# A change to a kernel

A Trainium2 kernel in raw Bass. Each change is traced through the code before it is run; then its result is given, and at the end why.

## The inputs

From the reference program:

~~~python
kernel_name = 'mk_decoder_preln_d2_seqx_r4_004f61'
~~~

The reference program's inputs, by name, type and shape:

~~~text
x: float32 [32, 100, 256]
ctx_768: float32 [32, 361, 192]
mask_BxS2_bk0: bool [32, 361]
mask_1x1xSxS2_bk0: bool [1, 1, 100, 361]
L0_attn_w_qkv: float32 [256, 768]
L0_attn_w_proj: float32 [256, 256]
L0_xattn_ln_x_g: float32 [192]
L0_xattn_ln_x_b: float32 [192]
L0_xattn_ln_l_g: float32 [256]
L0_xattn_ln_l_b: float32 [256]
L0_xattn_qn_g: float32 [64]
L0_xattn_kn_g: float32 [64]
L0_xattn_Wq: float32 [256, 256]
L0_xattn_Wkv: float32 [512, 192]
L0_xattn_Wlkv: float32 [512, 256]
L0_xattn_Wo: float32 [256, 256]
L0_xattn_bo: float32 [256]
L0_ffn_in_proj_w: float32 [768, 256]
L0_ffn_in_proj_b: float32 [768]
L0_ffn_out_proj_w: float32 [256, 256]
L0_ffn_out_proj_b: float32 [256]
L0_ffn_gate_w: float32 [8, 256]
L0_ffn_gate_b: float32 [8]
L0_ffn_expert_w: float32 [8, 256, 256]
L0_ffn_expert_b: float32 [8, 256]
L0_ffn_ln1_w: float32 [256]
L0_ffn_ln1_b: float32 [256]
L0_ffn_ln2_w: float32 [256]
L0_ffn_ln2_b: float32 [256]
L1_attn_wq: float32 [256, 256]
L1_attn_bq: float32 [256]
L1_attn_wk: float32 [256, 256]
L1_attn_bk: float32 [256]
L1_attn_wv: float32 [256, 256]
L1_attn_bv: float32 [256]
L1_attn_wo: float32 [256, 256]
L1_attn_bo: float32 [256]
L1_attn_w1: float32 [16, 256]
L1_attn_b1: float32 [256]
L1_attn_w2: float32 [256, 16]
L1_attn_b2: float32 [16]
L1_attn_hadamard: float32 [8, 8]
L1_attn_rot: float32 [16, 8, 3]
L1_xattn_ln_gamma: float32 [256]
L1_xattn_ln_beta: float32 [256]
L1_xattn_Wq: float32 [256, 1024]
L1_xattn_Wkv: float32 [192, 2048]
L1_xattn_Wo: float32 [1024, 256]
L1_xattn_bo: float32 [256]
L1_ffn_shared_w1: float32 [1024, 256]
L1_ffn_shared_w2: float32 [256, 1024]
L1_ffn_experts_w1: float32 [8, 1024, 256]
L1_ffn_experts_w2: float32 [8, 256, 1024]
L1_ffn_gate_w: float32 [8, 256]
~~~

## The kernel

This version passes the check below. Parts that the changes do not touch are left out, as marked.

~~~python
from contextlib import ExitStack
import numpy as np
import concourse.bass as bass
from concourse import mybir
ALU = mybir.AluOpType
ACT = mybir.ActivationFunctionType
AX = mybir.AxisListType
F32 = mybir.dt.float32
BF16 = mybir.dt.bfloat16
U8 = mybir.dt.uint8
I32 = mybir.dt.int32
B, S, D = 32, 100, 256
P = 128
DC = D // P
CTX, CD = 361, 192
NH, HD = 16, 16
ROWS = 32
RG = P // ROWS
XH, XD = 4, 64
WH, WD = 16, 64
WI = WH * WD
WM = WI // P
NE = 8
HID = 4 * D
HM = HID // P
LANES = 2
PAIRS = B // LANES
BANK = 512
BANKS = 8 // LANES
MASKED = -1e30
CTX_TILES = [(0, P), (P, P), (2 * P, CTX - 2 * P)]
NT = len(CTX_TILES)
CTX_CHUNKS = [(0, P), (P, CD - P)]
QT = NH // RG
# ... lines 35 to 37 left out
def head_at(r, e, c):
    return 2 * RG * c + 2 * r + e
def semaphores(nc, ctx, phase, names):
    return Fields(**{n: ctx.enter_context(nc.semaphore(f"{phase}_{n}")) for n in names.split()})
def buffers(nc, ctx, phase, **shapes):
    return Fields(**{n: ctx.enter_context(nc.sbuf_tensor(f"{phase}_{n}", s, F32)) for n, s in shapes.items()})
def lanes_of(eng, pair):
    return [(lane, eng.snap(pair * LANES + lane), eng.snap(pair * LANES + lane + 1)) for lane in range(LANES)]
# ... lines 46 to 49 left out
def norm_stats(nc, dve, m, lanes, rows):
    for lane, b, n in lanes:
        nc.vector.bn_stats(m.stats[:, lane, :], rows(lane, b)).then_inc(m.done.stats, 1)
    dve.wait_ge(m.done.stats, lanes[-1][2])
    nc.vector.memset(m.hold[:, :], 0.0)
    for lane, b, n in lanes:
        nc.vector.bn_aggr(m.meanvar[:, lane, :], m.stats[:, lane, :]).then_inc(m.done.meanvar, 1)
# ... lines 57 to 64 left out
def turn(nc, g, out, rows, chunks):
    for c in range(chunks):
        last = nc.tensor.transpose(out[:, c * S:(c + 1) * S], rows[:, c * P:(c + 1) * P], g.ident[0:S, 0:S])
    return last
# ... lines 69 to 76 left out
        m1 = norm_of(nc, ctx, name + "_ln")
# ... lines 78 to 86 left out
        bank = lambda lane, k: g.psum[:, lane * BANKS + k, :]
        banks = lambda lane, a, b: g.psum[:, lane * BANKS + a:lane * BANKS + b, :]
# ... lines 89 to 366 left out
    for lane, b, n in lanes:
# ... lines 368 to 372 left out
    for lane, b, n in lanes:
        dve.wait_ge(z.cmp, n)
        nc.vector.tensor_tensor(u.equal[:, lane, :, :], u.equal[:, lane, :, :], g.before[:, :, :], ALU.mult).then_inc(z.ties, 1)
    for lane, b, n in lanes:
        dve.wait_ge(z.ties, n)
        nc.vector.tensor_tensor(u.above[:, lane, :, :], u.above[:, lane, :, :], u.equal[:, lane, :, :], ALU.add).then_inc(z.behind, 1)
    for lane, b, n in lanes:
        dve.wait_ge(z.behind, n)
        nc.vector.reduce_sum(u.rank[:, lane, :], u.above[:, lane, :, :], AX.X).then_inc(z.rank, 1)
def normed_cross_phase(nc, g, w, ctx_in):
    KT = NT + 1
    KEYS = NT * P + S
    PAD = (CTX, NT * P)
    width = [P] * NT + [S]
    with ExitStack() as ctx:
# ... lines 388 to 400 left out
        t.heads, t.headsT = t.y, t.qT
        bias = ctx.enter_context(nc.sbuf_tensor("cross_bias", [B, KEYS], BF16))
        pick = ctx.enter_context(nc.sbuf_tensor("cross_pick", [B, LANES, S], BF16))
        m1, m2 = norm_of(nc, ctx, "cross_ln"), norm_of(nc, ctx, "cross_ln_l")
        bank = lambda lane, k: g.psum[:, lane * BANKS + k, :]
        banks = lambda lane, a, b: g.psum[:, lane * BANKS + a:lane * BANKS + b, :]
# ... lines 407 to 555 left out
        def _(dve):
# ... lines 557 to 562 left out
            with dve.Fori(0, PAIRS) as pair:
# ... lines 564 to 629 left out
                for lane, b, n in lanes:
                    dve.wait_ge(s.rowsum, n)
                    o = bank(lane, 0)[0:S, 0:XH * (XD + 1)].rearrange("s (h d) -> s h d", d=XD + 1)
                    nc.vector.tensor_tensor(t.heads[:, lane, :].rearrange("s (h d) -> s h d", d=XD), o[:, :, 0:XD],
                                            t.rowsum[:, lane, :].unsqueeze(2).broadcast_to([S, XH, XD]), ALU.mult).then_inc(s.heads, 1)
                for lane, b, n in lanes:
                    dve.wait_ge(s.proj_ready, n)
                    nc.vector.tensor_tensor(g.x[:, b, :], g.x[:, b, :], bank(lane, 2)[0:S, 0:D], ALU.add)
TWO_PI_HI = float(np.float32(6.28125))
# ... lines 639 to 664 stand in the diff
            nc.gpsimd.memset(t.sin[:, :, :], 0.0).then_inc(s.filled, 1)
            with pool.Fori(0, PAIRS) as pair:
                for lane, b, n in lanes_of(pool, pair):
                    norm_root(nc, pool, g, m1, lane, n)
# ... lines 669 to 741 stand in the diff
            act.wait_ge(s.angle, 1)
            nc.scalar.activation(t.sin[:, 0:NQ // 2, :], t.angle[:, :, :], ACT.Sin).then_inc(s.sine, 1)
# ... lines 744 to 770 stand in the diff
            nc.vector.tensor_scalar(t.turns[:, :, :], w.rot[:, :, :], 0.25 / np.pi, None, ALU.mult).then_inc(s.turns, 1)
            dve.wait_ge(s.turns, 1)
            nc.vector.tensor_copy(whole[:, :, :], t.turns[:, :, :]).then_inc(s.whole_i, 1)
            dve.wait_ge(s.whole_i, 1)
            nc.vector.tensor_copy(t.turns[:, :, :], whole[:, :, :]).then_inc(s.whole, 1)
            nc.vector.tensor_scalar(t.near[:, :, :], w.rot[:, :, :], 0.5, None, ALU.mult).then_inc(s.whole, 1)
            dve.wait_ge(s.whole, 2)
            nc.vector.scalar_tensor_tensor(t.near[:, :, :], t.turns[:, :, :], -TWO_PI_HI, t.near[:, :, :], ALU.mult, ALU.add).then_inc(s.near, 1)
            dve.wait_ge(s.near, 1)
            nc.vector.scalar_tensor_tensor(t.near[:, :, :], t.turns[:, :, :], -TWO_PI_LO, t.near[:, :, :], ALU.mult, ALU.add).then_inc(s.near, 1)
            dve.wait_ge(s.near, 2)
            nc.vector.tensor_scalar(t.angle[:, :, :], t.near[:, :, :], PI_BELOW, -PI_BELOW, ALU.min, ALU.max).then_inc(s.angle, 1)
            dve.wait_ge(s.angle, 1)
            nc.vector.scalar_tensor_tensor(t.size[:, :, :], t.angle[:, :, :], -1.0, t.angle[:, :, :], ALU.mult, ALU.max).then_inc(s.size, 1)
            dve.wait_ge(s.size, 1)
            nc.vector.tensor_scalar(t.size[:, :, :], t.size[:, :, :], -1.0, float(np.pi / 2), ALU.mult, ALU.add).then_inc(s.size, 1)
            for e in range(2):
# ... lines 788 to 862 stand in the diff
KM = WM
MADE = [("k", 0), ("k", 1), ("k", 2), ("k", 3), ("y", 0), ("k", 4), ("k", 5), ("k", 6), ("k", 7), ("q", 0), ("q", 1)] + [
    ("v", 2 * j + half) for j in range(len(WIDE_TILES)) for half in range(2)]
# ... lines 866 to 868 left out
def wide_cross_phase(nc, g, w, ctxT_in):
    TMAX = WIDE_TILES[0][1]
    with ExitStack() as ctx:
# ... lines 872 to 879 left out
        bias = ctx.enter_context(nc.sbuf_tensor("wide_bias", [S, CTX], BF16))
        m1 = norm_of(nc, ctx, "wide_ln")
        scores = lambda i: g.psum[0:S, i % 2 * ITEM:(i % 2 + 1) * ITEM, 0:CTX]
        turned, out_bank, make_bank = lambda j: g.psum[:, 4 + j, :], g.psum[:, 6, :], g.psum[:, 7, :]
# ... lines 884 to 894 left out
        FIRST = (0, 0, 1, 1)
# ... lines 896 to 913 left out
        def _(pe):
# ... lines 915 to 918 left out
            def make(batch, u):
                lane, b, n, pairs = batch
# ... lines 921 to 943 left out
            def score(batch, i):
                lane, b, n, pairs = batch
# ... lines 946 to 950 left out
                for j in range(ITEM):
                    h = i * ITEM + j
                    rows = slice(WD * (h % 2), WD * (h % 2 + 1))
                    last = nc.tensor.matmul(scores(i)[:, j, :], t.qT[rows, lane, h // 2, :], t.kT[rows, lane, h // 2, :], start=False, stop=True)
                last.then_inc(a[i].scores_ready, 1)
            def heads_out(batch, i):
                lane, b, n, pairs = batch
# ... lines 958 to 1016 left out
        def keep(eng, copy, scaled, batch, u):
            lane, b, n, pairs = batch
            kind, i = MADE[u]
            eng.wait_ge(made[u], n)
            if kind == "y":
                for c in range(DC):
                    last = nc.scalar.activation(t.yT[:, lane, c, :], make_bank[:, c * S:(c + 1) * S], ACT.Identity,
                                                bias=w.ln[:, DC + c:DC + c + 1], scale=w.ln[:, c:c + 1])
# ... lines 1025 to 1028 left out
            else:
                kw, heads = WIDE_TILES[i // 2][1], slice(i % 2 * WH // 2, (i % 2 + 1) * WH // 2)
# ... lines 1031 to 1033 left out
        def _(act):
# ... lines 1035 to 1044 left out
            def run(batch, after):
                lane, b, n, pairs = batch
                for i in range(ITEMS):
                    end = i == ITEMS - 1
                    if not end:
                        weigh(batch, i + 1)
                    elif after:
                        weigh(after, 0)
                    if 2 * i < BETWEEN:
                        keep_by_act(after, 2 * i)
                    elif end:
                        keep_by_act(after, BETWEEN)
                    act.wait_ge(a[i].turned_ready, n)
                    nc.scalar.copy(t.probsT[:, i % 2, 0, :], turned(0)[0:TMAX, 0:NT * S]).then_inc(a[i].probsT_act, 1)
                    if 2 * i < BETWEEN:
                        keep_by_act(after, 2 * i + 1)
                    elif end:
                        keep_by_act(after, BETWEEN + 1)
                keep_by_act(after, BETWEEN + 2)
                act.wait_ge(s.headsT_ready, n)
                nc.scalar.copy(t.headsT[:, lane, 0:4, :], four(turned(0))).then_inc(s.headsT_act, 1)
                keep_by_act(after, BETWEEN + 3)
                keep_by_act(after, BETWEEN + 4)
# ... lines 1068 to 1072 left out
        def _(dve):
# ... lines 1074 to 1086 left out
            def stats(batch):
                norm_stats(nc, dve, m1, [batch[0:3]], lambda lane, b: g.x[:, b, :])
            def apply(batch):
                lane, b, n, pairs = batch
                norm_apply(nc, dve, m1, lane, n, t.y[:, lane, :], g.x[:, b, :], s.y)
# ... lines 1092 to 1094 left out
            def divide(batch, i):
                lane, b, n, pairs = batch
# ... lines 1097 to 1101 left out
            def run(batch, after):
                lane, b, n, pairs = batch
                if after:
                    stats(after)
                for i in range(ITEMS):
                    end = i == ITEMS - 1
                    if not end:
# ... lines 1109 to 1115 stand in the diff
                    elif end:
                        keep_by_dve(after, BETWEEN)
                    dve.wait_ge(a[i].turned_ready, n)
                    nc.vector.tensor_copy(t.probsT[:, i % 2, 1, :], turned(1)[0:TMAX, 0:NT * S]).then_inc(a[i].probsT_dve, 1)
                    if i > 0:
                        divide(batch, i - 1)
                    if 2 * i < BETWEEN:
                        keep_by_dve(after, 2 * i + 1)
                    elif end:
                        keep_by_dve(after, BETWEEN + 1)
                divide(batch, ITEMS - 1)
                keep_by_dve(after, BETWEEN + 2)
                dve.wait_ge(s.headsT_ready, n)
                nc.vector.tensor_copy(t.headsT[:, lane, 4:8, :], four(turned(1))).then_inc(s.headsT_dve, 1)
                keep_by_dve(after, BETWEEN + 3)
                dve.wait_ge(s.proj_ready, n)
                nc.vector.scalar_tensor_tensor(g.x[:, b, :], out_bank[0:S, 0:D], t.any[:, :], g.x[:, b, :], ALU.mult, ALU.add).then_inc(s.added, 1)
                keep_by_dve(after, BETWEEN + 4)
# ... lines 1134 to 1142 left out
UT = UNIT * S
UNITS = B // UNIT
def gate_phase(nc, g, w, f):
    with ExitStack() as ctx:
# ... lines 1147 to 1150 left out
        m1 = norm_of(nc, ctx, "gate_ln")
        bank = lambda lane, k: g.psum[:, lane * BANKS + k, :]
# ... lines 1153 to 1222 left out
def experts_phase(nc, g, w, f, w1_in, w2_in):
    with ExitStack() as ctx:
# ... lines 1225 to 1229 left out
        out_ready, scaled, added = (s.out_ready0, s.out_ready1), (s.scaled0, s.scaled1), (s.added0, s.added1)
# ... lines 1231 to 1282 left out
        def _(pool):
            with pool.Fori(0, EXPERTS // RING) as turn_:
                for k in range(RING):
                    with pool.Fori(0, UPAIRS) as pair:
                        for lane, unit, n in units(pool, turn_, k, pair):
                            for c in range(DC):
                                pool.wait_ge(scaled[c], pool.snap(n + 1))
                                part = f.sum[:, c, bass.ds(unit * UT, UT)]
# ... lines 1291 to 1313 left out
        bank = lambda lane, k: g.psum[:, lane * BANKS + k, :]
# ... lines 1315 to 1350 left out
def decoder(nc, i, out):
    with ExitStack() as ctx:
# ... lines 1353 to 1355 left out
                            before=sb("before", [S, NE, NE]), eps=sb("eps", [P, 1]), neg_half=sb("neg_half", [P, 32]))
        g.psum = ctx.enter_context(nc.psum_tensor("banks", [P, 8, BANK], F32))
# ... lines 1358 to 1368 left out
        with ExitStack() as late, ExitStack() as early:
# ... lines 1370 to 1380 left out
            cross_w = Fields(**{n: weight(early, "cross", "cross_" + n, shape) for n, shape in dict(
                q=[P, DC, D], kv0=[P, 2 * D], kv1=[CD - P, 2 * D], lkv=[P, DC, 2 * D], proj=[P, DC, D], proj_b=[1, D], ln_l=[P, 2 * DC],
                ln_x0=[P, 2], ln_x1=[CD - P, 2], qn_g=[P, 1], kn_g=[P, 1]).items()}, mask=weight(early, "cross", "cross_mask", [B, CTX], U8))
            mix_w = Fields(**{n: weight(early, "mix", "mix_" + n, shape) for n, shape in dict(
# ... lines 1385 to 1392 stand in the diff
            normed_cross_phase(nc, g, cross_w, i["ctx"])
            clear_semaphores(nc)
            causal_phase(nc, g, mix_w, True)
# ... lines 1396 to 1413 left out
def constants():
    f = np.float32
    short = lambda v: (v.astype(f).view(np.uint32) >> 16).astype(np.uint16)
    i = np.arange(S)
    inv = (1.0 / f(10000.0) ** (np.arange(0, HD, 2, dtype=f) / f(HD))).astype(f)
    ang = (i.astype(f)[:, None] * inv[None, :]).astype(f)
# ... lines 1420 to 1431 stand in the diff
    a = {n: np.asarray(v) for n, v in inputs.items()}
    rows = lambda m: np.ascontiguousarray(m.reshape(m.shape[0] // P, P, m.shape[1]).transpose(1, 0, 2))
    cols = lambda v: np.ascontiguousarray(v.reshape(-1, P).T)
    wide = lambda v: np.ascontiguousarray(np.broadcast_to(v, (S, v.shape[-1])))
    arrays = dict(constants(), x=a["x"],
# ... lines 1437 to 1441 left out
        ctx=a["ctx_768"], cross_mask=a["mask_BxS2_bk0"],
        cross_q=rows(a["L0_xattn_Wq"].T), cross_kv0=np.ascontiguousarray(a["L0_xattn_Wkv"].T[0:P]), cross_kv1=np.ascontiguousarray(a["L0_xattn_Wkv"].T[P:CD]),
        cross_lkv=rows(a["L0_xattn_Wlkv"].T), cross_proj=rows(a["L0_xattn_Wo"].T), cross_proj_b=a["L0_xattn_bo"].reshape(1, D),
        cross_ln_l=np.concatenate([cols(a["L0_xattn_ln_l_g"]), cols(a["L0_xattn_ln_l_b"])], 1),
        cross_ln_x0=np.stack([a["L0_xattn_ln_x_g"][0:P], a["L0_xattn_ln_x_b"][0:P]], 1), cross_ln_x1=np.stack([a["L0_xattn_ln_x_g"][P:], a["L0_xattn_ln_x_b"][P:]], 1),
        cross_qn_g=np.tile(a["L0_xattn_qn_g"], P // XD).reshape(P, 1), cross_kn_g=np.tile(a["L0_xattn_kn_g"], P // XD).reshape(P, 1),
# ... lines 1448 to 1456 stand in the diff
        wide_proj_b=a["L1_xattn_bo"].reshape(1, D), wide_ln=np.concatenate([cols(a["L1_xattn_ln_gamma"]), cols(a["L1_xattn_ln_beta"])], 1),
        moe_gate=rows(a["L1_ffn_gate_w"].T),
        moe_w1=np.stack([rows(m.T) for m in [a["L1_ffn_shared_w1"], *a["L1_ffn_experts_w1"]]]),
# ... lines 1460 to 1466 left out
~~~

## The check

Each version is built for the chip and then run in the instruction-level simulator with its race detector on. The run must end, and the outputs must be finite and agree with the reference within bounds. A version can fail by a data race, a semaphore race, a deadlock, NaN or inf, wrong values, a read of memory that it has not written, or a refusal by the build. The simulator fills memory that was never written with NaN and refuses most reads of bytes that still belong to an earlier tile. The race detector takes semaphore waits and drains, with what follows from them, as order. Queue order serves between TensorE's matmuls and transposes, except in the row-tile case below; on another engine it does not order a compute instruction's write after an earlier compute instruction's read, whatever the distance. It also counts as data races, when nothing orders them, two engines on one PSUM bank and 32-partition quadrant, reads included; two matmuls from different row tiles of one tiling mode into one bank and quadrant; and two Pool instructions in which different Q7 cores both read or both write the same 16 partitions, the cores being counted from each operand's start partition. A wait on an engine's compute instruction covers its earlier compute instructions. Most reads of SBUF or PSUM bytes last written under another tensor's name are refused, padding included.

## Change 1, to the kernel above

~~~diff
--- before.py
+++ after.py
@@ -639,26 +639,48 @@
 TWO_PI_LO = float(2 * np.pi - 6.28125)
 PI_BELOW = float(np.nextafter(np.float32(np.pi), np.float32(0)))
 NQ = 8
+ROTATED = NH // RG
+SETS = 2
+GROUPS = [(lane, part) for part in (1, 0) for lane in range(LANES)]
+VROWS = 32
 def rotation_phase(nc, g, w):
-    ROUNDS = 8
+    STEPS = len(GROUPS) * RG
     with ExitStack() as ctx:
-        s = semaphores(nc, ctx, "rot", "filled folded_ready folded turns whole_i whole near angle size cosine sine k_bias y yT_ready yT qkv_ready q kv "
-                       "vectors_ready vectors turned mixed_im mixed squares norms kT_ready kmax kmin spread_in spread_ready ends inverse ratios ratio mean_ready heads "
-                       "headsT_ready headsT proj_ready")
-        h_ready = [ctx.enter_context(nc.semaphore(f"rot_tanh_in_ready{k}")) for k in range(ROUNDS)]
-        h_done = [ctx.enter_context(nc.semaphore(f"rot_tanh{k}")) for k in range(ROUNDS)]
-        VW = 2 * NQ
-        t = buffers(nc, ctx, "rot", y=[S, LANES, D], yT=[P, LANES, DC, S], q=[P, LANES, 2, 2 * DC * S], v=[S, LANES, D],
-                    h=[P, LANES, 2, DC, 2, QT * S], w2=[P, DC, VW], b2=[S, VW], k_bias=[P, 2, DC], cos=[S, PAIRS, NH], sin=[S, PAIRS, NH],
-                    turns=[S, 4, NH], near=[S, 4, NH], angle=[S, 4, NH], size=[S, 4, NH],
-                    vec=[S, LANES, 2, NH, VW], by_cos=[S, LANES, 2, NH, NQ], by_sin=[S, LANES, 2, NH, NQ], mixed=[S, LANES, 2, NH, NQ],
-                    norms=[S, LANES, 2, NH], ends=[NH, LANES, 2], spread=[NH, LANES, 2, NH], span=[S, LANES, 2, NH],
-                    ratios=[S, LANES, 2, NH], inverse=[S, LANES, 2, NH], ratio=[S, LANES, NH], heads=[S, LANES, D], headsT=[P, LANES, DC, S])
-        whole = ctx.enter_context(nc.sbuf_tensor("rot_whole", [S, 4, NH], I32))
+        s = semaphores(nc, ctx, "rot", "filled folded_ready folded turns whole_i whole near angle size cosine sine k_bias y yT_ready yT mean_ready mean "
+                       "k_norms_ready k_norms kT_ready kmin spread_in spread_ready ends q_norms_ready span inverse ratios ratio heads headsT_ready headsT "
+                       "proj_ready added")
+        each = lambda name, count: [ctx.enter_context(nc.semaphore(f"rot_{name}{k}")) for k in range(count)]
+        qk_ready, q_kept, k_kept, v_ready, v_kept = (each(n, LANES) for n in ("qk_ready", "q_kept", "k_kept", "v_ready", "v_kept"))
+        h_ready, h_done = each("tanh_in_ready", STEPS), each("tanh", STEPS)
+        vectors_ready, turned, mixed_ready, squares = (each(n, len(GROUPS)) for n in ("vectors_ready", "turned", "mixed_ready", "squares"))
+        t = buffers(nc, ctx, "rot", y=[S, LANES, D], yT=[P, LANES, DC, S], q=[P, SETS, LANES, 2, QT * S], v=[S, LANES, D],
+                    h=[P, 2, DC, QT * S], w2=[P, DC, VROWS], b2=[P, 1], k_bias=[P, 2, DC], cos=[P, PAIRS, ROTATED], sin=[P, PAIRS, ROTATED],
+                    turns=[P, 4, ROTATED], near=[P, 4, ROTATED], angle=[P, 4, ROTATED], size=[P, 4, ROTATED],
+                    by_cos=[P, LANES, 2, QT * S], by_sin=[P, LANES, 2, QT * S], squares=[VROWS, LANES, 2, QT * S],
+                    k_norms=[S, LANES, NH], k_ends=[NH, 2 * LANES], spread=[NH, 2 * LANES, NH], ends=[S, 2, LANES * NH], span=[S, 2, LANES * NH],
+                    inverse=[S, 2, LANES * NH], ratios=[S, 2, LANES * NH], ratio=[S, LANES, NH], mean=[S, LANES, D], heads=[S, LANES, D],
+                    headsT=[P, LANES, DC, S])
+        whole = ctx.enter_context(nc.sbuf_tensor("rot_whole", [P, 4, ROTATED], I32))
         m1 = norm_of(nc, ctx, "rot_ln")
-        bank = lambda lane, k: g.psum[:, lane * BANKS + k, :]
-        banks = lambda lane, a, b: g.psum[:, lane * BANKS + a:lane * BANKS + b, :]
+        tanh_in = lambda k, m: g.psum[:, k % 2 * DC + m, 0:QT * S]
+        vec = lambda group: g.psum[:, 4 + group % 2, :]
+        make, side = g.psum[:, 6, :], g.psum[:, 7, :]
+        by_lane = lambda ps: ps[0:S, :].rearrange("s (l d) -> s l d", l=LANES)
+        by_chunk = lambda ps: ps[:, 0:LANES * DC * S].rearrange("p (l c s) -> p l c s", l=LANES, c=DC)
         block = ctx.enter_context(nc.Block())
+        def pair_of(eng, pair):
+            fixed = isinstance(pair, int)
+            at = (lambda e: e) if fixed else eng.snap
+            return pair, at(pair + 1), [(lane, at(pair * LANES + lane), at(pair * LANES + lane + 1)) for lane in range(LANES)]
+        def pairs(eng, run):
+            with eng.Fori(0, PAIRS // SETS - 1) as two:
+                some = [(k % SETS, *pair_of(eng, eng.snap(two * SETS + k))) for k in range(SETS + 1)]
+                for k in range(SETS):
+                    run(some[k], some[k + 1])
+            ends = [(k % SETS, *pair_of(eng, PAIRS - SETS + k)) for k in range(SETS)]
+            run(ends[0], ends[1])
+            run(ends[1], None)
+        FIRST = (0, *pair_of(None, 0))
         @block.gpsimd
         def _(pool):
             nc.gpsimd.memset(t.cos[:, :, :], 1.0).then_inc(s.filled, 1)
@@ -669,73 +691,131 @@
         @block.tensor
         def _(pe):
             pe.wait_ge(g.loaded.rot, g.total.rot)
-            for part in range(2):
+            for c in range(DC):
+                nc.tensor.matmul(make[:, c * VROWS:(c + 1) * VROWS], w.w2T[:, c * P:(c + 1) * P], w.hadamard[:, 0:VROWS], start=True, stop=True)
+            nc.tensor.matmul(side[:, 0:1], w.hadamard[:, :], w.b2[:, :], start=True, stop=True).then_inc(s.folded_ready, 1)
+            pe.wait_ge(s.folded, 1)
+            def make_rows(pr):
+                pe.wait_ge(s.y, pr[3][-1][2])
+                for lane in range(LANES):
+                    last = turn(nc, g, make[:, lane * DC * S:], t.y[:, lane, :], DC)
+                last.then_inc(s.yT_ready, 1)
+            def make_qk(pr, lane):
+                if lane == 0:
+                    pe.wait_ge(s.yT, pr[2])
+                else:
+                    pe.wait_ge(q_kept[lane - 1], pr[2])
+                    pe.wait_ge(k_kept[lane - 1], pr[2])
+                for m in range(2 * DC):
+                    for c in range(DC):
+                        last = nc.tensor.matmul(make[:, m * S:(m + 1) * S], w.qkv[:, c, m * P:(m + 1) * P], t.yT[:, lane, c, :], start=(c == 0), stop=(c == DC - 1))
+                last.then_inc(qk_ready[lane], 1)
+            def make_v(pr, lane):
+                if lane == 0:
+                    pe.wait_ge(q_kept[LANES - 1], pr[2])
+                    pe.wait_ge(k_kept[LANES - 1], pr[2])
+                else:
+                    pe.wait_ge(v_kept[lane - 1], pr[2])
                 for c in range(DC):
-                    at = c * VW + part * NQ
-                    nc.tensor.matmul(bank(0, 0)[:, at:at + NQ], w.w2T[:, part, c * P:(c + 1) * P], w.hadamard[:, :], start=True, stop=True)
-                last = nc.tensor.matmul(bank(0, 1)[0:S, part * NQ:(part + 1) * NQ], w.b2[:, part, :], w.hadamard[:, :], start=True, stop=True)
-            last.then_inc(s.folded_ready, 1)
-            pe.wait_ge(s.folded, 1)
-            with pe.Fori(0, PAIRS) as pair:
-                lanes = lanes_of(pe, pair)
-                for lane, b, n in lanes:
-                    pe.wait_ge(s.y, n)
-                    turn(nc, g, bank(lane, 0), t.y[:, lane, :], DC).then_inc(s.yT_ready, 1)
-                for lane, b, n in lanes:
-                    pe.wait_ge(s.yT, n)
-                    for m in range(2 * DC):
-                        for c in range(DC):
-                            nc.tensor.matmul(bank(lane, 1 if m < DC else 3)[:, m % DC * S:(m % DC + 1) * S], w.qkv[:, c, m * P:(m + 1) * P],
-                                             t.yT[:, lane, c, :], start=(c == 0), stop=(c == DC - 1))
+                    nc.tensor.matmul(make[0:S, 0:D], t.yT[:, lane, c, :], w.qkv[:, c, 2 * D:3 * D], start=(c == 0), stop=False)
+                nc.tensor.matmul(make[0:S, 0:D], g.ones[0:1, 0:S], w.v_b[:, :], start=False, stop=True).then_inc(v_ready[lane], 1)
+            def mean(pr):
+                pe.wait_ge(v_kept[LANES - 1], pr[2])
+                last = nc.tensor.matmul(make[0:S, :], w.uniform[:, :], t.v[:, :, :].rearrange("s l d -> s (l d)"), start=True, stop=True)
+                last.then_inc(s.mean_ready, 1)
+            def first_layer(pr, k):
+                group, r = k // RG, k % RG
+                lane, part = GROUPS[group]
+                if r == 0:
+                    pe.wait_ge((k_kept if part else q_kept)[lane], pr[2])
+                rows = slice(ROWS * r, ROWS * (r + 1))
+                for m in range(DC):
+                    last = nc.tensor.matmul(tanh_in(k, m), w.w1[rows, m * P:(m + 1) * P], t.q[rows, pr[0], lane, part, :], start=True, stop=True)
+                last.then_inc(h_ready[k], 1)
+            def last_layer(pr, k):
+                group, r = k // RG, k % RG
+                if r == 0 and group >= 2:
+                    pe.wait_ge(turned[group - 2], pr[2])
+                pe.wait_ge(h_done[k], pr[2])
+                for m in range(DC):
+                    last = nc.tensor.matmul(vec(group)[VROWS * r:VROWS * (r + 1), 0:QT * S], t.w2[:, m, :], t.h[:, k % 2, m, :], start=(m == 0), stop=(m == DC - 1))
+                if r == RG - 1:
+                    last.then_inc(vectors_ready[group], 1)
+            def mix(pr, group, bank):
+                lane, part = GROUPS[group]
+                if lane == 0:
+                    pe.wait_ge(turned[group], pr[2])
+                    pe.wait_ge(turned[group + 1], pr[2])
+                nc.tensor.matmul(bank[0:VROWS, 0:QT * S], w.real[:, :], t.by_cos[:, lane, part, :], start=True, stop=False)
+                nc.tensor.matmul(bank[0:VROWS, 0:QT * S], w.imag[:, :], t.by_sin[:, 1 - lane, part, :], start=False, stop=True).then_inc(mixed_ready[group], 1)
+            def norms(pr, part, ready):
+                for lane in range(LANES):
+                    pe.wait_ge(squares[GROUPS.index((lane, part))], pr[2])
+                    for j in range(ROTATED):
+                        at = (lane * ROTATED + j) * RG
+                        last = nc.tensor.matmul(side[0:S, at:at + RG], t.squares[:, lane, part, j * S:(j + 1) * S], w.sum8[:, :], start=True, stop=True)
+                last.then_inc(ready, 1)
+            def run(pr, after):
+                n = pr[2]
+                for k in range(STEPS):
+                    if k < STEPS - 1:
+                        first_layer(pr, k + 1)
+                    elif after:
+                        first_layer(after, 0)
+                    if k == 0:
+                        mean(pr)
+                    elif k == 2 and after:
+                        pe.wait_ge(s.mean, n)
+                        make_rows(after)
+                    elif k == 4 and after:
+                        make_qk(after, 0)
+                    elif k == 11:
+                        norms(pr, 1, s.k_norms_ready)
+                    elif k == 12:
+                        pe.wait_ge(s.k_norms, n)
+                        for lane in range(LANES):
+                            last = nc.tensor.transpose(side[0:NH, lane * S:(lane + 1) * S], t.k_norms[:, lane, :], g.ident[0:S, 0:S])
+                        last.then_inc(s.kT_ready, 1)
+                    last_layer(pr, k)
+                    if k == 8:
+                        mix(pr, 0, side)
+                    elif k == 9:
+                        pe.wait_ge(squares[0], n)
+                        mix(pr, 1, side)
+                    elif k == 13:
+                        pe.wait_ge(s.spread_in, n)
+                        nc.tensor.matmul(side[0:S, 0:2 * LANES * NH], g.ones[0:NH, 0:S], t.spread[:, :, :].rearrange("h a b -> h (a b)"),
+                                         start=True, stop=True).then_inc(s.spread_ready, 1)
+                if after:
+                    make_qk(after, 1)
+                mix(pr, 2, vec(2))
+                mix(pr, 3, vec(3))
+                if after:
+                    make_v(after, 0)
+                pe.wait_ge(s.ends, n)
+                norms(pr, 0, s.q_norms_ready)
+                if after:
+                    make_v(after, 1)
+                pe.wait_ge(s.heads, n)
+                for lane in range(LANES):
+                    last = turn(nc, g, vec(0)[:, lane * DC * S:], t.heads[:, lane, :], DC)
+                last.then_inc(s.headsT_ready, 1)
+                pe.wait_ge(s.headsT, n)
+                for lane in range(LANES):
+                    rows = by_lane(vec(1))[:, lane, :]
                     for c in range(DC):
-                        nc.tensor.matmul(bank(lane, 2)[0:S, 0:D], t.yT[:, lane, c, :], w.qkv[:, c, 2 * D:3 * D], start=(c == 0), stop=False)
-                    nc.tensor.matmul(bank(lane, 2)[0:S, 0:D], g.ones[0:1, 0:S], w.v_b[:, :], start=False, stop=True).then_inc(s.qkv_ready, 1)
-                def last_layer(lane, n, k):
-                    part, half = k // 4, k // 2 % 2
-                    pe.wait_ge(h_done[k], n)
-                    for j in range(2):
-                        for e in range(2):
-                            for c in range(DC):
-                                at, o = (e * DC + c) * S, (part * NH + head_at(2 * half + j, e, c)) * VW
-                                for m in range(DC):
-                                    last = nc.tensor.matmul(bank(lane, 3)[0:S, o:o + VW], t.h[:, lane, k // 2 % 2, m, j, at:at + S], t.w2[:, m, :],
-                                                            start=(m == 0), stop=(m == DC - 1))
-                    return last
-                for k in range(ROUNDS):
-                    part, half, m = k // 4, k // 2 % 2, k % 2
-                    for lane, b, n in lanes:
-                        if k == 0:
-                            pe.wait_ge(s.q, n)
-                            pe.wait_ge(s.kv, n)
-                        else:
-                            pe.wait_ge(h_done[k - 1], n)
-                        for j in range(2):
-                            r = 2 * half + j
-                            rows = slice(ROWS * r, ROWS * (r + 1))
-                            last = nc.tensor.matmul(bank(lane, j)[:, 0:QT * S], w.w1[rows, m * P:(m + 1) * P], t.q[rows, lane, part, :], start=True, stop=True)
-                        last.then_inc(h_ready[k], 1)
-                    if k % 2 == 0 and k:
-                        for lane, b, n in lanes:
-                            last_layer(lane, n, k - 1)
-                for lane, b, n in lanes:
-                    last_layer(lane, n, ROUNDS - 1).then_inc(s.vectors_ready, 1)
-                for lane, b, n in lanes:
-                    nc.tensor.matmul(bank(lane, 2)[0:S, 0:D], w.uniform[:, :], t.v[:, lane, :], start=True, stop=True).then_inc(s.mean_ready, 1)
-                for lane, b, n in lanes:
-                    pe.wait_ge(s.norms, n)
-                    nc.tensor.transpose(bank(lane, 0)[0:NH, 0:S], t.norms[:, lane, 1, :], g.ident[0:S, 0:S]).then_inc(s.kT_ready, 1)
-                for lane, b, n in lanes:
-                    pe.wait_ge(s.spread_in, n)
-                    nc.tensor.matmul(bank(lane, 1)[0:S, 0:2 * NH], g.ones[0:NH, 0:S], t.spread[:, lane, :, :].rearrange("h a b -> h (a b)"),
-                                     start=True, stop=True).then_inc(s.spread_ready, 1)
-                for lane, b, n in lanes:
-                    pe.wait_ge(s.heads, n)
-                    turn(nc, g, bank(lane, 1), t.heads[:, lane, :], DC).then_inc(s.headsT_ready, 1)
-                for lane, b, n in lanes:
-                    pe.wait_ge(s.headsT, n)
-                    for c in range(DC):
-                        nc.tensor.matmul(bank(lane, 2)[0:S, 0:D], t.headsT[:, lane, c, :], w.proj[:, c, :], start=(c == 0), stop=False)
-                    nc.tensor.matmul(bank(lane, 2)[0:S, 0:D], g.ones[0:1, 0:S], w.proj_b[:, :], start=False, stop=True).then_inc(s.proj_ready, 1)
+                        nc.tensor.matmul(rows, t.headsT[:, lane, c, :], w.proj[:, c, :], start=(c == 0), stop=False)
+                    last = nc.tensor.matmul(rows, g.ones[0:1, 0:S], w.proj_b[:, :], start=False, stop=True)
+                last.then_inc(s.proj_ready, 1)
+                if after:
+                    pe.wait_ge(s.added, n)
+            make_rows(FIRST)
+            for lane in range(LANES):
+                make_qk(FIRST, lane)
+            for lane in range(LANES):
+                make_v(FIRST, lane)
+            first_layer(FIRST, 0)
+            pairs(pe, run)
         @block.scalar
         def _(act):
             act.wait_ge(s.filled, 2)
@@ -744,27 +824,63 @@
             act.wait_ge(s.size, 2)
             nc.scalar.activation(t.cos[:, 0:NQ // 2, :], t.size[:, :, :], ACT.Sin).then_inc(s.cosine, 1)
             act.wait_ge(s.k_bias, 1)
-            with act.Fori(0, PAIRS) as pair:
-                lanes = lanes_of(act, pair)
-                for lane, b, n in lanes:
-                    act.wait_ge(s.yT_ready, n)
-                    nc.scalar.copy(t.yT[:, lane, :, :], bank(lane, 0)[:, 0:DC * S].rearrange("p (c s) -> p c s", s=S)).then_inc(s.yT, 1)
-                for lane, b, n in lanes:
-                    act.wait_ge(s.qkv_ready, n)
-                    for e in range(2):
-                        for c in range(DC):
-                            at = (e * DC + c) * S
-                            nc.scalar.activation(t.q[:, lane, 1, at:at + S], bank(lane, 3)[:, c * S:(c + 1) * S], ACT.Identity,
-                                                 bias=t.k_bias[:, e, c:c + 1], scale=w.half[:, e:e + 1])
-                    nc.scalar.copy(t.v[:, lane, :], bank(lane, 2)[0:S, 0:D]).then_inc(s.kv, 1)
-                for k in range(ROUNDS):
-                    for lane, b, n in lanes:
-                        act.wait_ge(h_ready[k], n)
-                        nc.scalar.activation(t.h[:, lane, k // 2 % 2, k % 2, :, :], banks(lane, 0, 2)[:, :, 0:QT * S], ACT.Tanh,
-                                             bias=w.b1[:, k % 2:k % 2 + 1]).then_inc(h_done[k], 1)
-                for lane, b, n in lanes:
-                    act.wait_ge(s.headsT_ready, n)
-                    nc.scalar.copy(t.headsT[:, lane, :, :], bank(lane, 1)[:, 0:DC * S].rearrange("p (c s) -> p c s", s=S)).then_inc(s.headsT, 1)
+            def keep_rows(pr):
+                act.wait_ge(s.yT_ready, pr[2])
+                nc.scalar.copy(t.yT[:, :, :, :], by_chunk(make)).then_inc(s.yT, 1)
+            def keep_k(pr, lane):
+                act.wait_ge(q_kept[lane], pr[2])
+                for e in range(2):
+                    for c in range(DC):
+                        at = (e * DC + c) * S
+                        last = nc.scalar.activation(t.q[:, pr[0], lane, 1, at:at + S], make[:, (DC + c) * S:(DC + c + 1) * S], ACT.Identity,
+                                                    bias=t.k_bias[:, e, c:c + 1], scale=w.half[:, e:e + 1])
+                last.then_inc(k_kept[lane], 1)
+            def keep_v(pr, lane):
+                act.wait_ge(v_ready[lane], pr[2])
+                nc.scalar.copy(t.v[:, lane, :], make[0:S, 0:D]).then_inc(v_kept[lane], 1)
+            def tanh(pr, k):
+                act.wait_ge(h_ready[k], pr[2])
+                for m in range(DC):
+                    last = nc.scalar.activation(t.h[:, k % 2, m, :], tanh_in(k, m), ACT.Tanh, bias=w.b1[:, m:m + 1])
+                last.then_inc(h_done[k], 1)
+            def square(pr, group, bank):
+                lane, part = GROUPS[group]
+                act.wait_ge(mixed_ready[group], pr[2])
+                nc.scalar.activation(t.squares[:, lane, part, :], bank[0:VROWS, 0:QT * S], ACT.Square).then_inc(squares[group], 1)
+            def run(pr, after):
+                n = pr[2]
+                for k in range(STEPS):
+                    if k < STEPS - 1:
+                        tanh(pr, k + 1)
+                    elif after:
+                        tanh(after, 0)
+                    if k == 0:
+                        act.wait_ge(s.mean_ready, n)
+                        nc.scalar.copy(t.mean[:, :, :], by_lane(make)).then_inc(s.mean, 1)
+                    elif k == 2 and after:
+                        keep_rows(after)
+                    elif k == 4 and after:
+                        keep_k(after, 0)
+                    elif k == 8:
+                        square(pr, 0, side)
+                    elif k == 9:
+                        square(pr, 1, side)
+                if after:
+                    keep_k(after, 1)
+                square(pr, 2, vec(2))
+                square(pr, 3, vec(3))
+                if after:
+                    keep_v(after, 0)
+                    keep_v(after, 1)
+                act.wait_ge(s.headsT_ready, n)
+                nc.scalar.copy(t.headsT[:, :, :, :], by_chunk(vec(0))).then_inc(s.headsT, 1)
+            keep_rows(FIRST)
+            for lane in range(LANES):
+                keep_k(FIRST, lane)
+            for lane in range(LANES):
+                keep_v(FIRST, lane)
+            tanh(FIRST, 0)
+            pairs(act, run)
         @block.vector
         def _(dve):
             dve.wait_ge(g.loaded.rot, g.total.rot)
@@ -788,75 +904,83 @@
                 last = nc.vector.tensor_scalar(t.k_bias[:, e, :], w.qk_b[:, DC:2 * DC], w.half[:, e:e + 1], None, ALU.mult)
             last.then_inc(s.k_bias, 1)
             dve.wait_ge(s.folded_ready, 1)
-            nc.vector.tensor_copy(t.w2[:, :, :], bank(0, 0)[:, 0:DC * VW].rearrange("p (c v) -> p c v", v=VW))
-            nc.vector.tensor_copy(t.b2[:, :], bank(0, 1)[0:S, 0:VW]).then_inc(s.folded, 1)
+            nc.vector.tensor_copy(t.w2[:, :, :], make[:, 0:DC * VROWS].rearrange("p (c v) -> p c v", v=VROWS))
+            nc.vector.tensor_copy(t.b2[:, :], side[:, 0:1]).then_inc(s.folded, 1)
             dve.wait_ge(s.folded, 1)
             dve.wait_ge(s.sine, 1)
             dve.wait_ge(s.cosine, 1)
-            with dve.Fori(0, PAIRS) as pair:
-                lanes = lanes_of(dve, pair)
-                both = lanes[-1][2]
-                norm_stats(nc, dve, m1, lanes, lambda lane, b: g.x[:, b, :])
-                for lane, b, n in lanes:
+            def stats(pr):
+                norm_stats(nc, dve, m1, pr[3], lambda lane, b: g.x[:, b, :])
+            def apply(pr):
+                for lane, b, n in pr[3]:
                     norm_apply(nc, dve, m1, lane, n, t.y[:, lane, :], g.x[:, b, :], s.y)
-                for lane, b, n in lanes:
-                    dve.wait_ge(s.qkv_ready, n)
-                    for e in range(2):
-                        for c in range(DC):
-                            at = (e * DC + c) * S
-                            last = nc.vector.tensor_scalar(t.q[:, lane, 0, at:at + S], bank(lane, 1)[:, c * S:(c + 1) * S], w.qk_b[:, c:c + 1],
-                                                           w.half[:, e:e + 1], ALU.add, ALU.mult)
-                    last.then_inc(s.q, 1)
-                for lane, b, n in lanes:
-                    dve.wait_ge(s.vectors_ready, n)
-                    nc.vector.tensor_tensor(t.vec[:, lane, :, :, :].rearrange("s a h v -> s (a h) v"), bank(lane, 3)[0:S, :].rearrange("s (i v) -> s i v", v=VW),
-                                            t.b2[:, :].unsqueeze(1).broadcast_to([S, 2 * NH, VW]), ALU.add).then_inc(s.vectors, 1)
-                for lane, b, n in lanes:
-                    dve.wait_ge(s.vectors, both)
-                    for part in range(2):
-                        turn_by = lambda table: table[:, pair, :].unsqueeze(2).broadcast_to([S, NH, NQ])
-                        nc.vector.tensor_tensor(t.by_cos[:, lane, part, :, :], t.vec[:, lane, part, :, 0:NQ], turn_by(t.cos), ALU.mult)
-                        last = nc.vector.tensor_tensor(t.by_sin[:, lane, part, :, :], t.vec[:, 1 - lane, part, :, NQ:VW], turn_by(t.sin), ALU.mult)
-                    last.then_inc(s.turned, 1)
-                for lane, b, n in lanes:
-                    dve.wait_ge(s.turned, n)
-                    nc.vector.tensor_tensor(t.mixed[:, lane, :, :, :], t.by_cos[:, lane, :, :, :], t.by_sin[:, lane, :, :, :], ALU.add).then_inc(s.mixed, 1)
-                for lane, b, n in lanes:
-                    dve.wait_ge(s.mixed, n)
-                    nc.vector.tensor_tensor(t.by_cos[:, lane, :, :, :], t.mixed[:, lane, :, :, :], t.mixed[:, lane, :, :, :], ALU.mult).then_inc(s.squares, 1)
-                for lane, b, n in lanes:
-                    dve.wait_ge(s.squares, n)
-                    nc.vector.reduce_sum(t.norms[:, lane, :, :], t.by_cos[:, lane, :, :, :], AX.X).then_inc(s.norms, 1)
-                for lane, b, n in lanes:
-                    dve.wait_ge(s.kT_ready, n)
-                    nc.vector.reduce_max(t.ends[:, lane, 0:1], bank(lane, 0)[0:NH, 0:S], AX.X)
-                    nc.vector.tensor_reduce(t.ends[:, lane, 1:2], bank(lane, 0)[0:NH, 0:S], AX.X, ALU.min).then_inc(s.kmin, 1)
-                for lane, b, n in lanes:
-                    dve.wait_ge(s.kmin, n)
-                    for k in range(2):
-                        last = nc.vector.tensor_scalar(t.spread[:, lane, k, :], g.ident[0:NH, 0:NH], t.ends[:, lane, k:k + 1], None, ALU.mult)
-                    last.then_inc(s.spread_in, 1)
-                for lane, b, n in lanes:
-                    dve.wait_ge(s.spread_ready, n)
-                    nc.vector.tensor_tensor(t.span[:, lane, :, :], bank(lane, 1)[0:S, 0:2 * NH].rearrange("s (k h) -> s k h", h=NH),
-                                            t.norms[:, lane, 0, :].unsqueeze(1).broadcast_to([S, 2, NH]), ALU.mult).then_inc(s.ends, 1)
-                for lane, b, n in lanes:
-                    dve.wait_ge(s.ends, n)
-                    nc.vector.reciprocal(t.inverse[:, lane, :, :], t.span[:, lane, :, :]).then_inc(s.inverse, 1)
-                for lane, b, n in lanes:
-                    dve.wait_ge(s.inverse, n)
-                    nc.vector.tensor_tensor(t.ratios[:, lane, :, :], t.span[:, lane, :, :], t.inverse[:, lane, :, :], ALU.mult).then_inc(s.ratios, 1)
-                for lane, b, n in lanes:
-                    dve.wait_ge(s.ratios, n)
-                    nc.vector.tensor_tensor(t.ratio[:, lane, :], t.ratios[:, lane, 0, :], t.ratios[:, lane, 1, :], ALU.mult).then_inc(s.ratio, 1)
-                for lane, b, n in lanes:
-                    dve.wait_ge(s.ratio, n)
-                    dve.wait_ge(s.mean_ready, n)
-                    nc.vector.tensor_tensor(t.heads[:, lane, :].rearrange("s (h d) -> s h d", d=HD), bank(lane, 2)[0:S, 0:D].rearrange("s (h d) -> s h d", d=HD),
-                                            t.ratio[:, lane, :].unsqueeze(2).broadcast_to([S, NH, HD]), ALU.mult).then_inc(s.heads, 1)
-                for lane, b, n in lanes:
-                    dve.wait_ge(s.proj_ready, n)
-                    nc.vector.tensor_tensor(g.x[:, b, :], g.x[:, b, :], bank(lane, 2)[0:S, 0:D], ALU.add)
+            def keep_q(pr, lane):
+                dve.wait_ge(qk_ready[lane], pr[2])
+                for e in range(2):
+                    for c in range(DC):
+                        at = (e * DC + c) * S
+                        last = nc.vector.tensor_scalar(t.q[:, pr[0], lane, 0, at:at + S], make[:, c * S:(c + 1) * S], w.qk_b[:, c:c + 1],
+                                                       w.half[:, e:e + 1], ALU.add, ALU.mult)
+                last.then_inc(q_kept[lane], 1)
+            def turn_by(pr, group):
+                lane, part = GROUPS[group]
+                rows = vec(group)[:, 0:QT * S].rearrange("p (j s) -> p j s", s=S)
+                dve.wait_ge(vectors_ready[group], pr[2])
+                for table, out in ((t.cos, t.by_cos), (t.sin, t.by_sin)):
+                    last = nc.vector.scalar_tensor_tensor(out[:, lane, part, :].rearrange("p (j s) -> p j s", s=S), rows, t.b2[:, :],
+                                                          table[:, pr[1], :].unsqueeze(2).broadcast_to([P, ROTATED, S]), ALU.add, ALU.mult)
+                last.then_inc(turned[group], 1)
+            def run(pr, after):
+                n = pr[2]
+                if after:
+                    stats(after)
+                    apply(after)
+                for k in range(STEPS):
+                    if k == 4 and after:
+                        keep_q(after, 0)
+                    elif k == 11:
+                        dve.wait_ge(s.k_norms_ready, n)
+                        nc.vector.tensor_copy(t.k_norms[:, :, :].rearrange("s l h -> s (l h)"), side[0:S, 0:LANES * NH]).then_inc(s.k_norms, 1)
+                    if k % RG == RG - 1:
+                        turn_by(pr, k // RG)
+                    if k == 12:
+                        dve.wait_ge(s.kT_ready, n)
+                        kT = side[0:NH, 0:LANES * S].rearrange("h (l s) -> h l s", s=S)
+                        nc.vector.reduce_max(t.k_ends[:, 0:LANES], kT, AX.X)
+                        nc.vector.tensor_reduce(t.k_ends[:, LANES:2 * LANES], kT, AX.X, ALU.min).then_inc(s.kmin, 1)
+                        dve.wait_ge(s.kmin, n)
+                        nc.vector.tensor_tensor(t.spread[:, :, :], g.ident[0:NH, 0:NH].unsqueeze(1).broadcast_to([NH, 2 * LANES, NH]),
+                                                t.k_ends[:, :].unsqueeze(2).broadcast_to([NH, 2 * LANES, NH]), ALU.mult).then_inc(s.spread_in, 1)
+                    elif k == 13:
+                        dve.wait_ge(s.spread_ready, n)
+                        nc.vector.tensor_copy(t.ends[:, :, :].rearrange("s k h -> s (k h)"), side[0:S, 0:2 * LANES * NH]).then_inc(s.ends, 1)
+                if after:
+                    keep_q(after, 1)
+                dve.wait_ge(s.q_norms_ready, n)
+                nc.vector.tensor_tensor(t.span[:, :, :], side[0:S, 0:LANES * NH].unsqueeze(1).broadcast_to([S, 2, LANES * NH]), t.ends[:, :, :],
+                                        ALU.mult).then_inc(s.span, 1)
+                dve.wait_ge(s.span, n)
+                nc.vector.reciprocal(t.inverse[:, :, :], t.span[:, :, :]).then_inc(s.inverse, 1)
+                dve.wait_ge(s.inverse, n)
+                nc.vector.tensor_tensor(t.ratios[:, :, :], t.span[:, :, :], t.inverse[:, :, :], ALU.mult).then_inc(s.ratios, 1)
+                dve.wait_ge(s.ratios, n)
+                for lane in range(LANES):
+                    least, most = (t.ratios[:, k, lane * NH:(lane + 1) * NH].rearrange("s (e c r) -> s e c r", e=2, c=DC) for k in range(2))
+                    last = nc.vector.tensor_tensor(t.ratio[:, lane, :].rearrange("s (c r e) -> s e c r", c=DC, e=2), least, most, ALU.mult)
+                last.then_inc(s.ratio, 1)
+                dve.wait_ge(s.ratio, n)
+                dve.wait_ge(s.mean, n)
+                nc.vector.tensor_tensor(t.heads[:, :, :].rearrange("s l (h d) -> s (l h) d", d=HD), t.mean[:, :, :].rearrange("s l (h d) -> s (l h) d", d=HD),
+                                        t.ratio[:, :, :].rearrange("s l h -> s (l h)").unsqueeze(2).broadcast_to([S, LANES * NH, HD]), ALU.mult).then_inc(s.heads, 1)
+                dve.wait_ge(s.proj_ready, n)
+                for lane, b, nb in pr[3]:
+                    last = nc.vector.tensor_tensor(g.x[:, b, :], g.x[:, b, :], by_lane(vec(1))[:, lane, :], ALU.add)
+                last.then_inc(s.added, 1)
+            stats(FIRST)
+            apply(FIRST)
+            for lane in range(LANES):
+                keep_q(FIRST, lane)
+            pairs(dve, run)
 WIDE_TILES = [(0, 121), (121, 120), (241, 120)]
 ITEM = 2
 ITEMS = WH // ITEM
@@ -1109,7 +1233,7 @@
                         peak(batch, i + 1)
                     elif after:
                         peak(after, 0)
-                    if i == 0 and after:
+                    if i == 1 and after:
                         apply(after)
                     if 2 * i < BETWEEN:
                         keep_by_dve(after, 2 * i)
@@ -1385,8 +1509,9 @@
                 qkv=[P, DC, 3 * D], in_b=[P, 3 * DC], proj=[P, DC, D], proj_b=[1, D], gate=[P, DC, NE], gate_b=[1, NE], expert=[P, DC, NE * D],
                 expert_b=[NE, D], ln1_w=[S, D], ln1_b=[S, D], ln2_w=[S, D], ln2_b=[S, D], cos=[S, D], sin=[S, D]).items()})
             rot_w = Fields(**{n: weight(early, "rot", "rot_" + n, shape) for n, shape in dict(
-                qkv=[P, DC, 3 * D], qk_b=[P, 2 * DC], v_b=[1, D], proj=[P, DC, D], proj_b=[1, D], w1=[P, D], b1=[P, DC], w2T=[NQ, 2, D],
-                b2=[NQ, 2, S], hadamard=[NQ, NQ], rot=[S, 4, NH], half=[P, 2], uniform=[S, S]).items()})
+                qkv=[P, DC, 3 * D], qk_b=[P, 2 * DC], v_b=[1, D], proj=[P, DC, D], proj_b=[1, D], w1=[P, D], b1=[P, DC], w2T=[2 * NQ, D],
+                b2=[2 * NQ, 1], hadamard=[2 * NQ, RG * VROWS], rot=[P, 4, ROTATED], half=[P, 2], uniform=[S, S],
+                real=[P, VROWS], imag=[P, VROWS], sum8=[VROWS, RG]).items()})
             g.loads += wide_loads
             causal_phase(nc, g, self_w, False)
             clear_semaphores(nc)
@@ -1420,12 +1545,20 @@
     cos, sin = np.cos(ang).astype(f), np.sin(ang).astype(f)
     half = (np.arange(P)[:, None] // HD % 2 == np.arange(2)[None, :]).astype(f)
     e = np.arange(NE)
+    row, of = np.arange(P)[:, None], np.arange(VROWS)[None, :]
+    part_of = lambda part: ((row // VROWS == of // NQ) & (row % VROWS == part * NQ + of % NQ)).astype(f)
     return dict(
         ident=np.eye(P, dtype=f), ident_b=short(np.eye(P, dtype=f)),
         causal=short(np.tile(np.where(i[None, :] > i[:, None], f(MASKED), f(0)), (1, QT))),
-        half_scaled=half * f(HD ** -0.5), rot_half=half, rot_uniform=np.full((S, S), 1.0 / S, f), ones=np.ones((NH, P), f),
+        half_scaled=half * f(HD ** -0.5), rot_half=half, rot_real=part_of(0), rot_imag=part_of(1),
+        rot_sum8=(np.arange(VROWS)[:, None] // NQ == np.arange(RG)[None, :]).astype(f), rot_uniform=np.full((S, S), 1.0 / S, f), ones=np.ones((NH, P), f),
         before=np.broadcast_to((e[None, :] < e[:, None]).astype(f), (S, NE, NE)).copy(),
         mix_cos=np.tile(np.repeat(cos, 2, axis=1), (1, NH)), mix_sin=np.tile(np.stack([-sin, sin], -1).reshape(S, HD), (1, NH)))
+def two_blocks(m):
+    out = np.zeros((2 * NQ, RG, VROWS), m.dtype)
+    for part in range(2):
+        out[part * NQ:(part + 1) * NQ, :, part * NQ:(part + 1) * NQ] = m[:, None, :]
+    return out.reshape(2 * NQ, RG * VROWS)
 def kernel(**inputs):
     import concourse.bacc as bacc
     from concourse.bass_utils import run_bass_kernel_spmd
@@ -1448,9 +1581,9 @@
         rot_qkv=rows(np.concatenate([a["L1_attn_wq"], a["L1_attn_wk"], a["L1_attn_wv"]], 1)),
         rot_qk_b=np.concatenate([cols(a["L1_attn_bq"]), cols(a["L1_attn_bk"])], 1), rot_v_b=a["L1_attn_bv"].reshape(1, D),
         rot_proj=rows(a["L1_attn_wo"]), rot_proj_b=a["L1_attn_bo"].reshape(1, D), rot_w1=np.tile(a["L1_attn_w1"], (P // HD, 1)),
-        rot_b1=cols(a["L1_attn_b1"]), rot_w2T=np.ascontiguousarray(a["L1_attn_w2"].T.reshape(2, NQ, D).transpose(1, 0, 2)),
-        rot_b2=np.ascontiguousarray(np.broadcast_to(a["L1_attn_b2"].reshape(2, NQ).T[:, :, None], (NQ, 2, S))), rot_hadamard=a["L1_attn_hadamard"],
-        rot_rot=np.ascontiguousarray(np.broadcast_to(a["L1_attn_rot"][:, :NQ // 2, 0].T, (S, NQ // 2, NH))),
+        rot_b1=cols(a["L1_attn_b1"]), rot_w2T=a["L1_attn_w2"].T,
+        rot_b2=a["L1_attn_b2"].reshape(2 * NQ, 1), rot_hadamard=two_blocks(a["L1_attn_hadamard"]),
+        rot_rot=np.repeat(a["L1_attn_rot"][:, :NQ // 2, 0][[[head_at(r, e, c) for e in range(2) for c in range(DC)] for r in range(RG)]].transpose(0, 2, 1), ROWS, axis=0),
         ctxT=np.ascontiguousarray(a["ctx_768"].transpose(2, 0, 1)), wide_mask=a["mask_1x1xSxS2_bk0"].reshape(S, CTX),
         wide_q=rows(a["L1_xattn_Wq"]), wide_k0=a["L1_xattn_Wkv"][0:P, 0:WI], wide_k1=a["L1_xattn_Wkv"][P:CD, 0:WI],
         wide_v0=a["L1_xattn_Wkv"][0:P, WI:], wide_v1=a["L1_xattn_Wkv"][P:CD, WI:], wide_proj=rows(a["L1_xattn_Wo"]),
~~~

### Trace

1. Hunks in order.
 - Rotation setup: new `GROUPS`, per-step and per-group semaphores, `t.q` with two sets, `t.h` with two slots. Banks are renamed: `tanh_in` 0-3, `vec` 4-5, `make` 6, `side` 7. New `pairs` loop.
 - TensorE, ScalarE and VectorE bodies are rewritten as a pipeline over 16 steps with `pr` and `after`.
 - Wide phase: `apply(after)` moves from `i == 0` to `i == 1`.
 - Weights: `w2T`, `b2`, `hadamard` and `rot` are reshaped; `real`, `imag` and `sum8` are new.
 - Constants and host arrays follow.

2. Loop counts. PAIRS=16 and SETS=2, so `Fori(0, PAIRS // SETS - 1)` makes 7 trips, running pairs 0..13. `some[2]` of the last trip is pair 14 with set 0. Then `ends` runs 14 with 15 following, then 15 with None. Every pair runs once, and the sets alternate. `pr[2]` is pair+1, matching one increment per pair; `s.y` gets two per pair and is waited at `pr[3][-1][2]`, which is 2·pair+2.

3. Operands and layouts. The folding matmuls have K=16: `w2T[:, c*P:(c+1)*P]` gives 128 rows against 32 hadamard columns, and `b2` gives `[128, 1]`. `scalar_tensor_tensor` has one PSUM tensor (`rows`) plus SBUF `t.b2` and the table; `t.span` has one PSUM input. These obey the Trainium skill's PSUM page, which allows VectorE one tensor input from PSUM. Norm columns are ordered (lane, e, c, r), and the ratio's `"s (c r e) -> s e c r"` output puts them back in `head_at` order. `rot_rot` is indexed by a 4×4 list, transposed and repeated 32 times to `[128, 4, 4]`. `t.cos` and `t.sin` are filled by the memsets before the activations. Nothing wrong shows here.

4. Are the tanh banks 0-3 safe, with row tiles changing by step? `first_layer(pr, k + 1)` reuses the banks of step k-1 from another row tile. `last_layer(k - 1)` has already done `pe.wait_ge(h_done[k], pr[2])` for its own step, which covers ScalarE's read and, through `h_ready`, the earlier matmuls. At k=0, step 1 reuses step 15's banks, and `last_layer(15)` waited. For `t.h`, ScalarE's wait on `h_ready[k + 1]` covers the TensorE reads in `last_layer(k - 1)`. Closed by those waits.

5. Banks 4-5. Steps 0-3 write bank 4 and 4-7 bank 5. Group 2 waits `turned[0]` and group 3 waits `turned[1]`. `mix(pr, 2, vec(2))` waits `turned[2]` and `turned[3]`. The `headsT` transposes come after `norms(pr, 0, ...)`, which waited `squares[2]` and `squares[3]`. The next pair's group 0 follows `pe.wait_ge(s.added, n)`. Ordered throughout.

6. Bank 6, `make`. The mean waits `v_kept[1]`; `make_rows(after)` waits `s.mean`; `make_qk(after, 0)` waits `s.yT`; `make_qk(after, 1)` waits `q_kept[0]` and `k_kept[0]`; `make_v` waits lane 1's pair, then `v_kept[0]`. VectorE and ScalarE both read this bank, but `keep_k` begins with `act.wait_ge(q_kept[lane], pr[2])`. SBUF reuse of `t.v`, `t.yT` and the `t.q` sets follows TensorE's `ready` increments. No gap.

7. Bank 7, `side`, has the most users, so steps 8 to 13 are run by hand for pair 0, n=1.
 - k=8, TensorE: `first_layer(9)`, `last_layer(8)`, `mix(pr, 0, side)`, increment `mixed_ready[0]`. ScalarE: `tanh(9)`, then `square(pr, 0, side)`, increment `squares[0]`.
 - k=9, TensorE: `first_layer(10)`, `last_layer(9)`, `pe.wait_ge(squares[0], n)`, `mix(pr, 1, side)`, increment `mixed_ready[1]`. ScalarE: `tanh(10)` with `h_done[10]`, then `square(pr, 1, side)`, which reads `side[0:32, 0:400]` and increments `squares[1]`.
 - k=10, TensorE: `first_layer(11)`, then `last_layer(10)`, waiting `h_done[10]`. ScalarE: `tanh(11)` with `h_done[11]`.
 - k=11, TensorE: `first_layer(12)`, then `norms(pr, 1, s.k_norms_ready)`, then `last_layer(11)`, waiting `h_done[11]`.

8. Does anything hold the first matmuls of `norms` behind ScalarE's `square(pr, 1, side)`? Inside `norms`, lane 0 runs `pe.wait_ge(squares[GROUPS.index((lane, part))], pr[2])`. `GROUPS` is [(0,1), (1,1), (0,0), (1,0)], so lane 0, part 1 gives index 0: `squares[0]`, already passed at k=9. It then issues four matmuls into `side[0:S, at:at + RG]`, at = 0, 4, 8, 12, that is, columns 0..15 on partitions 0..99. The wait on `squares[1]` comes only in the lane 1 trip, after those writes.

9. Other paths from `square(1)` to those writes:
 - `h_done[10]` is incremented by `tanh(10)`, which ScalarE issues before `square(1)`, so that wait does not cover it.
 - `h_done[11]`, which would cover it, is waited only in `last_layer(11)`, after `norms`.
 - `first_layer(12)` is group 3 with r=0 and waits `q_kept[1]` at n, set by VectorE before this run.
 - `last_layer(10)` has r=2 and waits no `turned`.
 
 No path exists. ScalarE's read of bank 7 in quadrant 0 and TensorE's write into the same bank, quadrant and columns are unordered. The Trainium skill's PSUM page says such a pair collides in hardware, even at disjoint columns; here the bytes overlap as well, so group 1's squares could also be spoiled.

10. The rest of bank 7. VectorE's copy to `t.k_norms` precedes the transposes by `s.k_norms`; the spread matmul waits `s.spread_in`; the closing norms wait `s.ends`; the next pair's `mix(0)` comes after `s.heads`, past VectorE's span read. In that second `norms`, lane 0 waits only `squares[2]`, but squares 2 and 3 read banks 4 and 5, so writing `side` does no harm. The gap is particular to part 1.

11. Could a hang come first? At k=2 TensorE waits `s.mean`, which ScalarE gives in its k=0 trip after `tanh(1)`; `make_qk(after, 0)` at k=4 needs ScalarE's k=2 trip, whose `tanh(3)` needs only `first_layer(3)`, issued before `make_rows`. `keep_q(after, 0)` precedes VectorE's `turn_by` at k=7, and the tail alternates in matching order. No cycle in this phase. For the wide phase's moved `apply`, TensorE's make order is in left-out lines, so nothing is claimed; that phase's weights are kept for layer 1's later cross attention, after rotation.

12. Weighing. The forecast is a data race on bank 7 between `square(pr, 1, side)` and the lane 0 matmuls of `norms(pr, 1, ...)`, present in every pair from the first. It rests on missing order rather than on timing, so it should be reported on any schedule. Nothing printed points to an earlier build refusal.

Verdict before the run: it fails with a data race (chance of passing: 4 in 100).

### Result

The version failed with a data race.

~~~text
PsumBankConflict: PSUM bank conflict (core 0): Activation READ(banks) and the earlier PE WRITE(banks) both use PSUM bank 7, partitions 0-31, and nothing orders them: the earlier instruction is PE instruction #7361 and engine Activation is only synchronized with PE instructions through #7352.
Prior Instruction I-1726 :  PE Matmult out=[dt.float32@banks_set+3592:[[4096, 100], [1, 4]]] in=[dt.float32@w_rot_sum8_set:[[4, 32], [1, 4]], dt.float32@rot_squares_set+600:[[1600, 32], [1, 100]]] start_tensor_calc=True stop_tensor_calc=True tile_size=(32, 128) tile_position=(0, 0) 
Current Instruction I-2384 : ACT Activation wait:S[rot_mixed_ready1]>=R[Activation_tmp_2338] out=[dt.float32@rot_squares_set+1200:[[1600, 32], [1, 400]]] in=[dt.float32@banks_set+3584:[[4096, 32], [1, 400]], 0, 1, 0] func=ActivationFunctionType.Square  update:S[rot_squares1]++1
~~~

## Trying a fix

Steps 8 and 9 found this. Prior PE write at banks+3592 is lane 0, `j = 2`, column 8 of bank 7; current Activation writes rot_squares+1200, group 1's square. Activation reaches only PE #7352, not #7361. Both `squares` waits must precede the first norm matmul.

~~~diff
--- before.py
+++ after.py
@@ -752,4 +752,5 @@
                 for lane in range(LANES):
                     pe.wait_ge(squares[GROUPS.index((lane, part))], pr[2])
+                for lane in range(LANES):
                     for j in range(ROTATED):
                         at = (lane * ROTATED + j) * RG
~~~

TensorE now waits `squares[0]` and `squares[1]` before it writes `side`, so group 1's read of bank 7 is ordered first. ScalarE reaches that square after `tanh(10)`, whose input is already issued. In the closing norms both mixes are issued before the waits, so no cycle appears. The instruction counts stay the same. The main risk is a second fault hidden until now, most of all in the wide phase, where `apply(after)` moved against left-out TensorE lines. Chance of passing: 82 in 100.

The patched version passed the check.

The run confirms that with both `squares` waits ahead of the matmuls the whole check passes, the moved wide `apply` included, though no run tested that hunk alone; the patched version was not run on a chip. The patch cures the fault. For part 0 it adds order that is not needed: the reason for "Both `squares` waits must precede the first norm matmul" exists in part 1 only, where an earlier wait on `h_done[11]` would cover the read too, and the closing norms give up lane 0's overlap with `square(pr, 3, vec(3))`.

## Why change 1 failed

The deciding rule is the one on the Trainium skill's PSUM page: TensorE and ScalarE may not touch one bank and quadrant unordered, reads included. Before the change no such pair existed here: VectorE computed the squares and norms in SBUF, and the `kT` transposes into PSUM waited on `s.norms`. A chip is exposed too: the page measures `PSUM_COLLISION` and wrong read data when such accesses overlap (not run).

The trace in hindsight. The forecast was right, by the true cause. Steps 8 and 9 decided it, and they hold. Step 11 left the moved wide `apply` open, on left-out lines; the patched version keeps that move and passed, which settles it for the simulator only.

To carry over. When a per-lane wait shares a loop with matmuls into one shared PSUM bank, check that the first lane's writes also follow the other lanes' readers of that bank in the quadrants they write, not only the reader whose result it needs.
